# A change to a kernel

A Trainium2 kernel in raw Bass for eight cores. Each change is traced through the code before it is run; then its result is given, and at the end why.

## The inputs

From the reference program:

~~~python
kernel_name = 'mk_recurrent_d1_jaxref_1024_8783a4'
~~~

The reference program's inputs, by name, type and shape, before any split over the cores:

~~~text
L0_attn_x: float32 [8, 4096, 1024]
L0_attn_decay_logit: float32 [1024]
L0_attn_W: float32 [1024, 1024]
L0_attn_b: float32 [1024]
L0_attn_conv_w: float32 [1024, 1, 5]
L0_attn_conv_b: float32 [1024]
L0_ffn_cn_w1: float32 [1024, 1024]
L0_ffn_cn_b1: float32 [1024]
L0_ffn_cn_w2: float32 [1024, 512]
L0_ffn_cn_b2: float32 [512]
L0_ffn_cn_w3: float32 [512, 256]
L0_ffn_cn_b3: float32 [256]
L0_ffn_cn_w4: float32 [256, 1]
L0_ffn_cn_b4: float32 [1]
L0_ffn_gc_w1: float32 [1024, 512]
L0_ffn_gc_b1: float32 [512]
L0_ffn_gc_w2: float32 [512, 256]
L0_ffn_gc_b2: float32 [256]
L0_ffn_gc_w3: float32 [256, 1]
L0_ffn_gc_b3: float32 [1]
L0_ffn_adaptive_range: float32 [1]
~~~

## The kernel

This version passes the check below. Parts that the changes do not touch are left out, as marked.

~~~python
import numpy as np
from contextlib import ExitStack
import concourse.bass as bass
import concourse.mybir as mybir
from concourse.bass_utils import run_bass_kernel_spmd
F32 = mybir.dt.float32
BF16 = mybir.dt.bfloat16
AF = mybir.ActivationFunctionType
ALU = mybir.AluOpType
AX = mybir.AxisListType
P = 128
D = 1024
NCH = D // P
T = 4096
TT = 256
NT = T // TT
# ... lines 17 to 29 left out
SV_GB2 = 42
# ... lines 31 to 33 left out
SV = 88
def build_nc():
    nc = bass.Bass("TRN2", target_bir_lowering=False)
    xt = nc.dram_tensor("x_t", [NT, P, NCH * TT], F32, kind="ExternalInput").ap()
# ... lines 38 to 44 left out
    sv_h = nc.dram_tensor("svec", [P, SV], F32, kind="ExternalInput").ap()
    sr_h = nc.dram_tensor("srow", [1, 4], F32, kind="ExternalInput").ap()
    yt = nc.dram_tensor("y_t", [NT, P, NCH * TT], F32, kind="ExternalOutput").ap()
    scr = nc.dram_tensor("scr_stats", [NB * 2 * P], F32, kind="Internal").ap()
    uses = [0] * 8
    slot = {}
    held = [None] * 8
    def place(key, bank):
        slot[key] = (bank, uses[bank], held[bank])
# ... lines 54 to 60 stand in the diff
        place(("u", 0, j), (2 * j) % 6)
        place(("v", 0, j), (2 * j + 1) % 6)
    place(("l2", 0, 0, 0), 2)
    place(("l2", 0, 0, 1), 3)
    place(("l3", 0, 0), 4)
    place(("l4", 0, 0), 5)
    for d in range(4):
        place(("a", 0, d), d)
# ... lines 69 to 72 left out
    for k in range(NT):
# ... lines 74 to 78 left out
        place(("l2", k, 1, 0), 2)
        place(("l2", k, 1, 1), 3)
# ... lines 81 to 86 left out
        if k + 1 < NT:
            place(("l2", k + 1, 0, 0), 0)
            place(("l2", k + 1, 0, 1), 2)
        place(("l2", k, 2, 0), 1)
        place(("l2", k, 2, 1), 3)
# ... lines 92 to 97 left out
    with ExitStack() as ctx:
        e_ = ctx.enter_context
        def sb(name, shape, dt):
            return e_(nc.sbuf_tensor(name, shape, dt))
# ... lines 102 to 106 left out
        w2b = sb("w2b", [P, NCH, 512], BF16)
# ... lines 108 to 112 left out
        svec = sb("svec_s", [P, SV], F32)
        srb = sb("srb", [P, 4], F32)
        a_t = sb("a_t", [P, NCH], F32)
        a_s = sb("a_s", [P, NCH], F32)
        oma = sb("oma", [P, NCH], F32)
        bsum = sb("bsum", [P, NCH], F32)
        half_b = sb("half_b", [P, 2], F32)
        c0col = sb("c0col", [P, 1], F32)
        c1col = sb("c1col", [P, 1], F32)
# ... lines 122 to 127 stand in the diff
        bnst = sb("bnst", [P, 4, 2, 6], F32)
        sd = sb("sd", [P, NB], F32)
        stat = sb("stat", [P, NT, 2, 2], F32)
        mrT = [sb(f"mrT{i}", [P, 32], F32) for i in range(2)]
        rm = sb("rm", [P, NB], F32)
        rmsum = sb("rmsum", [P, 1], F32)
        MR = sb("MR", [P, 512], F32)
        xn = [sb(f"xn{i}", [P, NCH * TT], F32) for i in range(3)]
        xnb = [sb(f"xnb{i}", [P, NCH, TT + 4], BF16) for i in range(2)]
        scanb = sb("scanb", [P, NCH, TT], F32)
# ... lines 138 to 140 left out
        h1 = [sb(f"h1_{i}", [P, NCH, TT], BF16) for i in range(2)]
# ... lines 142 to 146 left out
        al2 = sb("al2", [P, TT], F32)
        be2 = sb("be2", [P, TT], F32)
        al3, be3 = kt
        sv_ = [sb(f"sret{i}", [P, NCH * TT], F32) for i in range(2)]
        Zb = sb("Zb", [P, NCH * TT], F32)
        Ss = sb("Ss", [P, NCH * TT], F32)
        xsum = sb("xsum", [P, 4, TT], BF16)
        xr = [sb(f"xr{i}", [P, NCH * TT], F32) for i in range(2)]
# ... lines 155 to 161 stand in the diff
            return t[:].rearrange("p (c t) -> p c t", c=NCH)
        def bl(t):
            return t[:].rearrange("p (b f) -> p b f", b=2)
        def by_tile(t):
            return t[:].rearrange("p (t b) -> p t b", b=2)
        def shared(k):
            return pre[:].rearrange("p a b t -> p (a b) t") if k == 0 else ct(Ss)
        s_small = sem("s_small")
# ... lines 170 to 182 left out
        s_xl = sem("s_xl")
        s_out = [sem(f"s_out{i}") for i in range(2)]
# ... lines 185 to 200 left out
        s_gd = sem("s_gd")
# ... lines 202 to 204 left out
        s_cast = sem("s_cast")
        s_halo = sem("s_halo")
# ... lines 207 to 214 left out
        s_h1 = [sem(f"s_h1_{i}") for i in range(3)]
# ... lines 216 to 221 left out
        s_ev = sem("s_ev")
        s_zm = sem("s_zm")
        s_out3 = sem("s_out3")
        s_tg = sem("s_tg")
        s_f2 = sem("s_f2")
        s_fin = sem("s_fin")
        block = e_(nc.Block())
        def emptied(key):
            if key == "gz":
                return s_gd, 2
# ... lines 232 to 234 left out
            if kind == "z":
                return s_gd, 1
# ... lines 237 to 242 left out
            if kind == "l2":
# ... lines 244 to 248 left out
            return s_ev, 4 * k + key[2] + 1
        @block.sync
        def _(sync):
            sync.dma_start(out=svec[:], in_=sv_h).then_inc(s_small, 16)
            sync.dma_start(out=srb[:], in_=sr_h.broadcast_to([P, 4])).then_inc(s_small, 16)
            def ring_load(i):
                if i >= 5:
                    sync.wait_ge(s_z, i - 4)
                sync.dma_start(out=ring[i % 5][:], in_=xr_h[i]).then_inc(s_rl[i % 5], 16)
            def x_load(k):
                sync.dma_start(out=xn[k % 3][:], in_=xt[k]).then_inc(s_x[k % 3], 16)
            def w_load(i):
                if i >= 2:
                    sync.wait_ge(s_wc, i - 1)
                sync.dma_start(out=sv_[i % 2][:], in_=wts_h[i]).then_inc(s_wst[i % 2], 16)
# ... lines 264 to 269 left out
            def mean_spread(k):
                sync.wait_ge(s_mr, 16 * (k - 1))
                sync.dma_start(out=ct(xn[k % 3]), in_=MR[:, 0:TT].unsqueeze(1).broadcast_to([P, NCH, TT])
# ... lines 273 to 285 left out
            ring_load(10)
            ring_load(11)
            w_load(3)
            for i in range(12, NT):
                ring_load(i)
            for h in range(2):
                sync.wait_ge(s_mrT, h + 1)
                dst = scr[h * 4096:(h + 1) * 4096].rearrange("(j i q) -> i j q", i=4, q=32)
# ... lines 294 to 300 stand in the diff
                    else:
                        sync.wait_ge(s_out3, k)
                    mean_spread(k + 2)
                if k + 3 < NT:
# ... lines 305 to 319 stand in the diff
            pool.memset(ident, 1.0).then_inc(s_id, 1)
            pool.wait_ge(s_id, 1)
            pool.affine_select(out=ident, in_=ident, pattern=[[1, P]], compare_op=ALU.is_equal, fill=0.0,
                               base=0, channel_multiplier=-1).then_inc(s_id, 1)
            pool.wait_ge(s_small, 32)
            for i in range(40):
                d = pool.affine_select(
                    out=diag[:, i, :],
                    in_=svec[:, SV_CW + i:SV_CW + i + 1].broadcast_to([P, P]),
# ... lines 329 to 331 left out
            def halo(k):
                if k + 1 < NT:
                    pool.wait_ge(s_xn, k + 2)
                    pool.tensor_copy(out=xnb[k % 2][:, :, TT + 2:TT + 4], in_=ct(xn[(k + 1) % 3])[:, :, 0:2])
                    if k >= 1:
                        pool.wait_ge(s_ev, 4 * k)
                    pool.tensor_copy(out=xnb[(k + 1) % 2][:, :, 0:2],
                                     in_=ct(xn[k % 3])[:, :, TT - 2:TT]).then_inc(s_halo, 1)
                else:
                    pool.wait_ge(s_ev, 4 * (k - 1))
                    pool.memset(xnb[k % 2][:, :, TT + 2:TT + 4], 0.0).then_inc(s_halo, 1)
            def add_x(k):
                pool.wait_ge(s_nm[k % 3], 16 * ((k - 2) // 3 + 1))
                pool.dma_start(out=xn[k % 3][:], in_=xt[k], accum_op=ALU.add).then_inc(s_xc[k % 3], 16)
            def add_residual(k):
                pool.wait_ge(s_fin, k + 1)
                pool.dma_start(out=xr[k % 2][:], in_=xt[k], accum_op=ALU.add).then_inc(s_xa[k % 2], 16)
            pool.memset(xnb[0][:, :, 0:2], 0.0)
            pool.wait_ge(s_r, 2)
            pool.dma_start(out=w2b[:], in_=w2_h).then_inc(s_w2, 16)
# ... lines 352 to 365 left out
        def _(act):
            act.wait_ge(s_small, 32)
            act.activation(out=a_t[:], in_=svec[:, SV_DL:SV_DL + 8], func=AF.Tanh, scale=0.5).then_inc(s_at, 1)
            def filled(key):
                b, before, _ = slot[key]
                act.wait_ge(s_full[b], before + 1)
                return pb[b]
            def root(g):
                a, b = 2 * GROUPS[g][0], 2 * GROUPS[g][-1] + 2
                act.wait_ge(s_ve, g + 1)
                act.activation(out=sd[:, a:b], in_=sd[:, a:b], func=AF.Sqrt).then_inc(s_sq, 1)
            def cast_x(k):
                act.wait_ge(s_xn, k + 1)
                act.activation(out=xnb[k % 2][:, :, 2:TT + 2], in_=ct(xn[k % 3]), func=AF.Copy).then_inc(s_cast, 1)
            def cast_scan(k):
                act.wait_ge(s_scan, k + 1)
                act.activation(out=svb[:], in_=scanb[:], func=AF.Copy).then_inc(s_sv, 1)
            def gelu_u(k, j):
                bank = filled(("u", k, j))
                for m in (0, 1):
                    act.activation(out=h1[1][:, 2 * j + m, :], in_=bank[:, m * TT:(m + 1) * TT], func=AF.Gelu,
                                   bias=svec[:, SV_B1 + 2 * j + m:SV_B1 + 2 * j + m + 1]).then_inc(s_h1[0], 1)
            def snap(k, j):
                act.wait_ge(s_sh, 4 * k + j + 1)
                if k >= 2:
                    act.wait_ge(s_uv, 4 * (k - 1) + j + 1)
                bank = pb[slot[("u", k, j)][0]]
                act.activation(out=shared(k)[:, 2 * j:2 * j + 2, :], in_=bank[:].rearrange("p (c t) -> p c t", c=2),
                               func=AF.Copy).then_inc(s_snap, 1)
            def keep_u(k, j):
                bank = filled(("u", k, j))
                if k >= 1:
                    act.wait_ge(s_pm, 8 * (k - 1) + 4 + j + 1)
                act.activation(out=Us[:, 2 * j:2 * j + 2, :], in_=bank[:].rearrange("p (c t) -> p c t", c=2),
                               func=AF.Copy).then_inc(s_ku, 1)
            def gelu_pre(k, c, j):
                n = 8 * k + 4 * (c - 1) + j
                act.wait_ge(s_pre, n + 1)
                for m in (0, 1):
                    act.activation(out=h1[0][:, 2 * j + m, :], in_=pre[:, n % 4, m, :], func=AF.Gelu,
                                   bias=svec[:, SV_B1 + 2 * j + m:SV_B1 + 2 * j + m + 1]).then_inc(s_h1[c], 1)
            def gelu2(k, c, d):
                bank = filled(("l2", k, c, d))
                for m in (0, 1):
                    e = 2 * d + m
                    act.activation(out=h2[c == 0][:, e, :], in_=bank[:, m * TT:(m + 1) * TT], func=AF.Gelu,
                                   bias=svec[:, SV_B2 + e:SV_B2 + e + 1]).then_inc(s_h2[c], 1)
            def gelu3(k, c):
                bank = filled(("l3", k, c))
                for m in (0, 1):
                    act.activation(out=h3[c == 0][:, m, :], in_=bank[:, m * TT:(m + 1) * TT], func=AF.Gelu,
                                   bias=svec[:, SV_B3 + m:SV_B3 + m + 1]).then_inc(s_h3[c], 1)
            def tanh_k(k, c):
                bank = filled(("l4", k, c))
                act.activation(out=tk[c][:], in_=bank[:, 0:TT], func=AF.Tanh, scale=0.5,
                               bias=half_b[:, 0:1]).then_inc(s_tk[c], 1)
            def evict(k, d):
                bank = filled(("a", k, d))
                if d == 0 and k >= 2:
                    act.wait_ge(s_fin, k - 1)
                for m in (0, 1):
                    e = 2 * d + m
                    a = act.activation(out=ct(sv_[k % 2])[:, e, :], in_=bank[:, m * TT:(m + 1) * TT],
                                       func=AF.Identity, bias=bsum[:, e:e + 1])
                a.then_inc(s_ev, 1)
            def tanh_out(k):
                act.wait_ge(s_out3, k + 1)
                act.activation(out=Zb[:], in_=Zb[:], func=AF.Silu).then_inc(s_tg, 1)
            act.wait_ge(s_set, 1)
            root(0)
            root(1)
            cast_x(0)
            root(2)
            for j in range(3):
                snap(0, j)
            gelu_u(0, 0)
            keep_u(0, 0)
            gelu_u(0, 1)
            keep_u(0, 1)
            snap(0, 3)
            root(3)
            for j in (2, 3):
                gelu_u(0, j)
                keep_u(0, j)
            root(4)
            cast_x(1)
            cast_scan(0)
            gelu2(0, 0, 0)
# ... lines 454 to 524 stand in the diff
            dve.tensor_scalar(out=a_s[:], in0=a_t[:], scalar1=0.5, scalar2=0.5, op0=ALU.mult, op1=ALU.add)
            dve.tensor_scalar(out=oma[:], in0=a_t[:], scalar1=-0.5, scalar2=0.5, op0=ALU.mult, op1=ALU.add)
            dve.wait_ge(s_small, 32)
            dve.scalar_tensor_tensor(out=bsum[:], in0=svec[:, SV_BATT:SV_BATT + 8], scalar=1.0,
                                     in1=svec[:, SV_CONVB:SV_CONVB + 8], op0=ALU.mult, op1=ALU.add)
            dve.tensor_scalar(out=half_b[:], in0=srb[:, 0:2], scalar1=0.5, scalar2=None, op0=ALU.mult)
            for cc in range(2):
                dve.tensor_copy(out=w4b[:, cc, :], in_=svec[:, SV_W4 + cc:SV_W4 + cc + 1].broadcast_to([P, P]))
                dve.tensor_copy(out=gw3b[:, cc, :], in_=svec[:, SV_G3 + cc:SV_G3 + cc + 1].broadcast_to([P, P]))
            dve.memset(ones_f[:], 1.0)
# ... lines 535 to 541 left out
            def stats(g):
                for i in GROUPS[g]:
                    dve.wait_ge(s_rl[i % 5], 16 * (i // 5 + 1))
                    for b in range(2):
                        for h in range(2):
                            n = dve.bn_stats(out=bnst[:, 2 * (i % 2) + b, h, :],
                                             in_=bl(ring[i % 5])[:, b, h * 512:(h + 1) * 512])
                n.then_inc(s_bn, 1)
                dve.wait_ge(s_bn, g + 1)
                for i in GROUPS[g]:
                    for b in range(2):
                        n = dve.bn_aggr(out=stat[:, i, :, b], in_=bnst[:, 2 * (i % 2) + b, :, :])
# ... lines 554 to 556 left out
                dve.tensor_scalar(out=by_tile(sd)[:, a:b, :], in0=stat[:, a:b, 1, :], scalar1=float(EPS),
                                  scalar2=None, op0=ALU.add).then_inc(s_ve, 1)
            def inverse(g):
                a, b = GROUPS[g][0], GROUPS[g][-1] + 1
                dve.wait_ge(s_sq, g + 1)
                dve.reciprocal(out=stat[:, a:b, 1, :], in_=by_tile(sd)[:, a:b, :]).then_inc(s_r, 1)
            def turn(h):
                dve.wait_ge(s_r, group_of(8 * h + 7) + 1)
                settle(dve.tensor_scalar(out=stat[:, 8 * h:8 * h + 8, 0, :], in0=stat[:, 8 * h:8 * h + 8, 0, :],
                                         scalar1=-1.0, scalar2=None, op0=ALU.mult))
                dve.transpose(out=mrT[h][:],
                              in_=stat[:, 8 * h:8 * h + 8, :, :].rearrange("p t s b -> p (t s b)")).then_inc(s_mrT, 1)
            def spread_out(k):
                dve.wait_ge(s_id, 2)
                dve.wait_ge(s_r, group_of(k) + 1)
                for b in range(2):
                    for s in range(2):
                        n = 4 * k + 2 * b + s
                        i = dve.tensor_scalar(out=spread[:, n * P:(n + 1) * P], in0=ident,
                                              scalar1=stat[:, k, s, b:b + 1], scalar2=None, op0=ALU.mult)
                i.then_inc(s_spread, 1)
            def normalise(k):
                if k < 2:
                    x4 = xn[k % 3][:].rearrange("p (c b q) -> p c b q", c=NCH, b=2)
                    dve.wait_ge(s_full[4 + k], slot[("mr", k)][1] + 1)
                    mr4 = pb[4 + k][:].rearrange("p (b s q) -> p b s q", b=2, s=2)
                    dve.wait_ge(s_x[k % 3], 16)
                    dve.tensor_sub(out=x4, in0=x4,
                                   in1=mr4[:, :, 0, :].unsqueeze(1).broadcast_to([P, NCH, 2, P])).then_inc(s_ln1, 1)
                    dve.wait_ge(s_ln1, k + 1)
                    dve.tensor_mul(out=x4, in0=x4,
                                   in1=mr4[:, :, 1, :].unsqueeze(1).broadcast_to([P, NCH, 2, P])).then_inc(s_xn, 1)
                else:
                    dve.wait_ge(s_xc[k % 3], 16 * ((k - 2) // 3 + 1))
                    dve.tensor_mul(out=ct(xn[k % 3]), in0=ct(xn[k % 3]),
                                   in1=MR[:, TT:2 * TT].unsqueeze(1).broadcast_to([P, NCH, TT])).then_inc(s_xn, 1)
            def pair_sum(k):
                dve.wait_ge(s_cast, k + 1)
# ... lines 595 to 598 left out
            def v_part(k, j):
# ... lines 600 to 604 left out
                dve.tensor_sub(out=Vs[:, 2 * j:2 * j + 2, :], in0=shared(k)[:, 2 * j:2 * j + 2, :],
                               in1=pb[b][:].rearrange("p (c t) -> p c t", c=2)).then_inc(s_uv, 1)
            def scan(k):
                dve.wait_ge(s_xn, max(k + 1, 2))
                if k >= 1:
                    dve.wait_ge(s_sv, k)
                    dve.wait_ge(s_car, k)
                for c in range(NCH):
                    s = dve.tensor_tensor_scan(
                        out=scanb[:, c, :], data0=a_s[:, c:c + 1].broadcast_to([P, TT]),
                        data1=ct(xn[k % 3])[:, c, :], initial=carry[:, c:c + 1], op0=ALU.mult, op1=ALU.add)
                s.then_inc(s_scan, 1)
                dve.wait_ge(s_scan, k + 1)
                dve.tensor_copy(out=carry[:], in_=scanb[:, :, TT - 1]).then_inc(s_car, 1)
            def scale_w(i):
                dve.wait_ge(s_wst[i % 2], 16 * (i // 2 + 1))
                for b in range(2):
                    c = 2 * i + b
                    w = dve.tensor_scalar(out=wtsb[:, c, :], in0=bl(sv_[i % 2])[:, b, :],
                                          scalar1=oma[:, c:c + 1], scalar2=None, op0=ALU.mult)
                w.then_inc(s_wc, 1)
            def pair(t):
                return t[:].unsqueeze(1).broadcast_to([P, 2, TT])
            def whole(t):
                return t[:].unsqueeze(1).broadcast_to([P, NCH, TT])
            def coupling(c):
                return dve.tensor_scalar(out=tk[c][:], in0=tk[c][:], scalar1=c1col[:], scalar2=c0col[:],
                                         op0=ALU.mult, op1=ALU.add)
            def cycle1(k):
                dve.wait_ge(s_tk[0], k + 1)
                settle(coupling(0))
                def mul(j):
                    n = 8 * k + j
                    dve.wait_ge(s_uv, 4 * k + j + 1)
                    if k >= 1:
                        dve.wait_ge(s_h1[2], 8 * (k - 1) + 2 * j + 2)
                    dve.tensor_mul(out=pre[:, n % 4, :, :], in0=pair(tk[0]),
                                   in1=Vs[:, 2 * j:2 * j + 2, :]).then_inc(s_pm, 1)
                def add(j):
# ... lines 644 to 649 left out
                for j in range(4):
                    if j + 1 < 4:
                        mul(j + 1)
                    add(j)
            def cycle2(k):
# ... lines 655 to 658 left out
                settle(dve.tensor_scalar(out=al2[:], in0=kt[0][:], scalar1=-1.0, scalar2=1.0,
                                         op0=ALU.mult, op1=ALU.add))
                def mul(j):
                    n = 8 * k + 4 + j
                    dve.wait_ge(s_h1[1], 8 * k + 2 * j + 2)
# ... lines 664 to 666 left out
                def add(j):
                    n = 8 * k + 4 + j
                    dve.wait_ge(s_pm, n + 1)
                    dve.tensor_add(out=pre[:, n % 4, :, :], in0=pre[:, n % 4, :, :],
                                   in1=Vs[:, 2 * j:2 * j + 2, :]).then_inc(s_pre, 1)
                mul(0)
                for j in range(4):
# ... lines 674 to 687 stand in the diff
                dve.tensor_mul(out=ct(x), in0=whole(be3), in1=ct(x)).then_inc(s_zm, 1)
                dve.wait_ge(s_zm, k + 1)
                dve.tensor_add(out=ct(Zb)[:, 0:2, :], in0=ct(Zb)[:, 0:2, :], in1=ct(x)[:, 4:6, :])
                dve.tensor_sub(out=ct(Zb)[:, 2:4, :], in0=ct(Zb)[:, 2:4, :], in1=ct(x)[:, 6:8, :])
# ... lines 692 to 709 stand in the diff
            stats(1)
            inverse(1)
            spread_out(1)
            normalise(0)
            dve.wait_ge(s_w1, 16)
            dve.tensor_add(out=wy[:], in0=w1b[:, 0:4, :], in1=w1b[:, 4:8, :]).then_inc(s_wy, 1)
            dve.wait_ge(s_wy, 1)
# ... lines 717 to 723 left out
            scan(0)
# ... lines 725 to 740 left out
            for g in range(7, 10):
                stats(g)
                inverse(g)
            turn(1)
            dve.wait_ge(s_r, len(GROUPS))
            settle(dve.tensor_mul(out=by_tile(rm), in0=stat[:, :, 0, :], in1=stat[:, :, 1, :]))
            dve.reduce_sum(out=rmsum[:], in_=rm[:], axis=AX.X)
# ... lines 748 to 756 stand in the diff
            dve.wait_ge(s_ga, 3)
            settle(dve.tensor_mul(out=tgf[:, 1:2], in0=tgf[:, 0:1], in1=srb[:, 2:3]))
            dve.tensor_scalar(out=c0col[:], in0=tgf[:, 1:2], scalar1=0.7, scalar2=0.1, op0=ALU.mult, op1=ALU.add)
            settle(dve.tensor_scalar(out=c1col[:], in0=srb[:, 2:3], scalar1=0.3, scalar2=None, op0=ALU.mult))
# ... lines 761 to 780 stand in the diff
                b, _, before = slot[key]
                if before is not None:
                    pe.wait_ge(*emptied(before))
                return pb[b], s_full[b]
# ... lines 785 to 794 stand in the diff
                bank, full = empty(("mr", k))
                pe.wait_ge(s_spread, k + 1)
                for n in range(4):
                    i = pe.matmul(out=bank[:, n * P:(n + 1) * P], lhsT=ones_f[:],
                                  rhs=spread[:, (4 * k + n) * P:(4 * k + n + 1) * P], start=True, stop=True)
                i.then_inc(full, 1)
            def product(bank, j, parts, first=True, whole_bank=False):
                for m in (0, 1):
                    e = slice((2 * j + m) * P, (2 * j + m + 1) * P)
                    for n, (w, x) in enumerate(parts):
                        i = pe.matmul(out=bank[:, m * TT:(m + 1) * TT], lhsT=w[:, e], rhs=x,
                                      start=(first and n == 0 and not (whole_bank and m == 1)),
                                      stop=(n == len(parts) - 1), skip_group_check=whole_bank)
                return i
            def y_net(k, j):
                bank, full = empty(("v", k, j))
                x = xnb[k % 2]
                product(bank, j, [(wy[:, n, :], x[:, c, 2:TT + 2]) for n, c in enumerate((0, 1, 6, 7))]
                        ).then_inc(full, 1)
            def s_net(k, j):
                bank, _ = empty(("u", k, j))
                if j == 0:
                    pe.wait_ge(s_xs, k + 1)
                product(bank, j, [(w1b[:, c, :], xsum[:, n, :]) for n, c in enumerate((0, 1, 6, 7))],
                        whole_bank=True).then_inc(s_sh, 1)
            def u_net(k, j):
                bank, full = pb[slot[("u", k, j)][0]], s_full[slot[("u", k, j)][0]]
# ... lines 822 to 838 stand in the diff
                    for cc in range(4):
                        if m == 0 and cc % 2 == 0:
                            pe.wait_ge(s_h2[c], 4 * k + cc + 2)
                        i = pe.matmul(out=bank[:, m * TT:(m + 1) * TT], lhsT=w3b[:, cc, m * P:(m + 1) * P],
                                      rhs=h2[c == 0][:, cc, :], start=(cc == 0), stop=(cc == 3))
                i.then_inc(full, 1)
            def layer4(k, c):
                bank, full = empty(("l4", k, c))
                for cc in range(2):
                    pe.wait_ge(s_h3[c], 2 * k + cc + 1)
                    i = pe.matmul(out=bank[:, 0:TT], lhsT=w4b[:, cc, :], rhs=h3[c == 0][:, cc, :],
                                  start=(cc == 0), stop=(cc == 1))
                i.then_inc(full, 1)
            def attention(k, e):
                key = ("a", k, e // 2)
                bank, full = empty(key) if e % 2 == 0 else (pb[slot[key][0]], s_full[slot[key][0]])
                if e == 0:
                    pe.wait_ge(s_sv, k + 1)
                    pe.wait_ge(s_halo, k + 1)
                o = bank[:, (e % 2) * TT:(e % 2 + 1) * TT]
                for c in range(NCH):
                    pe.matmul(out=o, lhsT=wtsb[:, c, e * P:(e + 1) * P], rhs=svb[:, c, :],
                              start=(c == 0), stop=False)
                for t in range(5):
                    i = pe.matmul(out=o, lhsT=diag[:, e * 5 + t, :], rhs=xnb[k % 2][:, e, t:t + TT],
                                  start=False, stop=(t == 4))
                if e % 2 == 1:
                    i.then_inc(full, 1)
            pe.wait_ge(s_set, 1)
            spread_rows(0)
            z_sum(0)
            spread_rows(1)
            z_sum(1)
            z_sum(2)
            pe.wait_ge(s_w1, 16)
            pe.wait_ge(s_wy, 1)
            pe.wait_ge(s_cast, 1)
            for j in range(3):
                y_net(0, j)
                s_net(0, j)
            pe.wait_ge(s_wx, 1)
            u_net(0, 0)
            u_net(0, 1)
            z_sum(3)
            y_net(0, 3)
            s_net(0, 3)
            u_net(0, 2)
            u_net(0, 3)
            for i in range(4, 7):
                z_sum(i)
            pe.wait_ge(s_w2, 16)
            layer2(0, 0)
            pe.wait_ge(s_w3, 16)
            layer3(0, 0)
            layer4(0, 0)
            for i in range(7, 12):
# ... lines 895 to 916 stand in the diff
            for m in range(4):
                for c in range(NCH):
# ... lines 919 to 925 stand in the diff
            for m in range(2):
                for c in range(4):
# ... lines 928 to 968 stand in the diff
    x = np.asarray(inputs["L0_attn_x"], dtype=np.float32)
    W = np.asarray(inputs["L0_attn_W"], dtype=np.float32)
    svec = np.zeros((P, SV), dtype=np.float32)
    def col_layout(v, nch):
        return np.ascontiguousarray(np.asarray(v, dtype=np.float32).reshape(nch, P).T)
    svec[:, SV_DL:SV_DL + 8] = col_layout(inputs["L0_attn_decay_logit"], 8)
    svec[:, SV_BATT:SV_BATT + 8] = col_layout(inputs["L0_attn_b"], 8)
    svec[:, SV_CONVB:SV_CONVB + 8] = col_layout(inputs["L0_attn_conv_b"], 8)
    svec[:, SV_B1:SV_B1 + 8] = col_layout(inputs["L0_ffn_cn_b1"], 8)
    svec[:, SV_B2:SV_B2 + 4] = col_layout(inputs["L0_ffn_cn_b2"], 4)
    svec[:, SV_B3:SV_B3 + 2] = col_layout(inputs["L0_ffn_cn_b3"], 2)
    svec[:, SV_GB1:SV_GB1 + 4] = col_layout(inputs["L0_ffn_gc_b1"], 4)
    svec[:, SV_GB2:SV_GB2 + 2] = col_layout(inputs["L0_ffn_gc_b2"], 2)
    cw = np.asarray(inputs["L0_attn_conv_w"], np.float32).reshape(D, 5)
    svec[:, SV_CW:SV_CW + 40] = cw.reshape(NCH, P, 5).transpose(1, 0, 2).reshape(P, 40)
    svec[:, SV_W4:SV_W4 + 2] = col_layout(inputs["L0_ffn_cn_w4"], 2)
    svec[:, SV_G3:SV_G3 + 2] = col_layout(inputs["L0_ffn_gc_w3"], 2)
# ... lines 986 to 992 left out
    common = {
# ... lines 994 to 1000 left out
        "svec": svec,
# ... lines 1002 to 1014 left out
    for r in res.results:
        yt = np.asarray(r["y_t"]).reshape(NT, P, NCH, TT).transpose(2, 1, 0, 3)
        outs.append(yt.reshape(D, T).T)
    out = np.stack(outs, axis=0)
    return np.ascontiguousarray(out).astype(np.float32)
~~~

## The check

Each version is built for the chip and then run in the instruction-level simulator with its race detector on. The run must end, and the outputs must be finite and agree with the reference within bounds. A version can fail by a data race, a semaphore race, a deadlock, NaN or inf, wrong values, a read of memory that it has not written, or a refusal by the build. The simulator fills memory that was never written with NaN and refuses most reads of bytes that still belong to an earlier tile.

## Change 1, to the kernel above

~~~diff
--- before.py
+++ after.py
@@ -54,7 +54,6 @@
         uses[bank] += 1
         held[bank] = key
     held[6] = ("z", 0)
-    held[7] = ("z", 1)
     place(("mr", 0), 4)
     place(("mr", 1), 5)
     for j in range(4):
@@ -122,6 +121,7 @@
         tgf = sb("tgf", [P, 2], F32)
         carry = sb("carry", [P, NCH], F32)
         ones_f = sb("ones_f", [P, P], F32)
+        sel = sb("sel", [P, 4], F32)
         gcvb = sb("gcvb", [P, NCH], BF16)
         gch1b = sb("gch1b", [P, 4], BF16)
         gch2b = sb("gch2b", [P, 2], BF16)
@@ -155,7 +155,7 @@
         pb = [e_(nc.psum_tensor(f"pb{i}", [P, 512], F32)) for i in range(8)]
         gw1b = sv_[1][:].bitcast(BF16).rearrange("p (c m) -> p c m", c=NCH)
         ring = [xr[0], xr[1], Zb, Ss, xn[2]]
-        z_row = scanb[0:1].rearrange("p c t -> p (c t)")
+        z_sb = scanb[:, 0, :]
         spread = scanb[:].rearrange("p c t -> p (c t)")
         ident = Us[:, 0, 0:P]
         def ct(t):
@@ -294,7 +294,7 @@
                 for i in range(4):
                     sync.dma_start(out=dst[i], in_=mrT[h][32 * i:32 * i + 32, :]).then_inc(s_scr, 16)
             mr_load(2)
-            for k in range(NT + 1):
+            for k in range(NT):
                 if k + 2 < NT:
                     if k == 0:
                         sync.wait_ge(s_z, 15)
@@ -305,15 +305,18 @@
                     mr_load(k + 3)
                 if k == NT - 1:
                     sync.wait_ge(s_out3, NT - 2)
-                    sync.dma_start(out=xn[(NT - 2) % 3 - 1][:], in_=xt[NT - 1]).then_inc(s_xl, 16)
-                if k == NT:
-                    sync.wait_ge(s_fin, NT)
-                elif k >= 1:
+                    sync.dma_start(out=xn[(NT - 3) % 3][:], in_=xt[NT - 1]).then_inc(s_xl, 16)
+                if k >= 1:
                     sync.wait_ge(s_xa[(k - 1) % 2], 16 * ((k - 1) // 2 + 1))
-                if k >= 1:
                     sync.dma_start(out=yt[k - 1], in_=xr[(k - 1) % 2][:]).then_inc(s_out[(k - 1) % 2], 16)
+            for h in range(2):
+                sync.wait_ge(s_fin, NT + h)
+                sync.dma_start(
+                    out=yt[NT - 1].rearrange("p (g h f) -> p g h f", g=2, h=2)[:, :, h, :],
+                    in_=xr[(NT - 1) % 2][:].rearrange("p (g h f) -> p g h f", g=2, h=2)[:, :, h, :]
+                ).then_inc(s_out[(NT - 1) % 2], 16)
             sync.wait_ge(s_out[0], 16 * (NT // 2))
-            sync.wait_ge(s_out[1], 16 * (NT // 2))
+            sync.wait_ge(s_out[1], 16 * (NT // 2 + 1))
         @block.gpsimd
         def _(pool):
             pool.dma_start(out=w1b[:], in_=w1_h).then_inc(s_w1, 16)
@@ -454,71 +457,75 @@
             gelu2(0, 0, 1)
             gelu3(0, 0)
             tanh_k(0, 0)
-            for g in range(5, 10):
+            for g in range(5, 8):
                 root(g)
             evict(0, 0)
             evict(0, 1)
+            root(8)
+            evict(0, 2)
+            root(9)
+            act.activation(out=gch2b[:, 0:1], in_=svec[:, SV_GB2:SV_GB2 + 1], func=AF.Gelu)
             bank = filled("g1")
             for m in range(4):
                 a = act.activation(out=gch1b[:, m:m + 1], in_=bank[:, m:m + 1], func=AF.Gelu,
                                    bias=svec[:, SV_GB1 + m:SV_GB1 + m + 1])
             a.then_inc(s_ga, 1)
-            evict(0, 2)
             bank = filled("g2")
             for m in range(2):
                 a = act.activation(out=gch2b[:, m:m + 1], in_=bank[:, m:m + 1], func=AF.Gelu,
                                    bias=svec[:, SV_GB2 + m:SV_GB2 + m + 1])
             a.then_inc(s_ga, 1)
-            evict(0, 3)
             bank = filled("g3")
             act.activation(out=tgf[:, 0:1], in_=bank[:, 0:1], func=AF.Tanh, scale=0.5,
                            bias=half_b[:, 1:2]).then_inc(s_ga, 1)
+            evict(0, 3)
             for k in range(NT):
-                gelu_pre(k, 1, 0)
+                for j in range(4):
+                    gelu_pre(k, 1, j)
                 if k >= 1:
                     evict(k, 0)
-                gelu_pre(k, 1, 1)
-                if k >= 1:
                     evict(k, 1)
-                gelu_pre(k, 1, 2)
-                gelu_pre(k, 1, 3)
-                if k >= 1:
-                    evict(k, 2)
                     if k + 1 < NT:
                         cast_x(k + 1)
                 gelu2(k, 1, 0)
                 gelu2(k, 1, 1)
                 gelu3(k, 1)
-                if k >= 1:
+                tanh_k(k, 1)
+                if k >= 1:
+                    evict(k, 2)
+                    tanh_out(k - 1)
                     evict(k, 3)
-                tanh_k(k, 1)
-                if k >= 1:
-                    tanh_out(k - 1)
                 if k + 1 < NT:
-                    for j in range(3):
+                    for j in range(4):
                         snap(k + 1, j)
+                    gelu_pre(k, 2, 0)
                     gelu_u(k + 1, 0)
-                    snap(k + 1, 3)
-                    gelu_u(k + 1, 1)
-                for j in range(4):
-                    gelu_pre(k, 2, j)
-                    if k + 1 < NT:
-                        keep_u(k + 1, j)
-                        if j < 2:
-                            gelu_u(k + 1, j + 2)
-                if k + 1 < NT:
+                    keep_u(k + 1, 0)
+                    gelu_pre(k, 2, 1)
+                    for j in range(1, 4):
+                        gelu_u(k + 1, j)
+                    keep_u(k + 1, 1)
+                    gelu_pre(k, 2, 2)
+                    gelu_pre(k, 2, 3)
                     gelu2(k + 1, 0, 0)
+                    keep_u(k + 1, 2)
+                    keep_u(k + 1, 3)
                     gelu2(k + 1, 0, 1)
                     cast_scan(k + 1)
-                gelu2(k, 2, 0)
+                    gelu3(k + 1, 0)
+                    gelu2(k, 2, 0)
+                    tanh_k(k + 1, 0)
+                else:
+                    for j in range(4):
+                        gelu_pre(k, 2, j)
+                    gelu2(k, 2, 0)
                 gelu2(k, 2, 1)
-                if k + 1 < NT:
-                    gelu3(k + 1, 0)
                 gelu3(k, 2)
-                if k + 1 < NT:
-                    tanh_k(k + 1, 0)
                 tanh_k(k, 2)
-            tanh_out(NT - 1)
+            for h in range(2):
+                act.wait_ge(s_out3, NT + h)
+                z = ct(Zb).rearrange("p (g h d) t -> p g h d t", g=2, h=2)[:, :, h, :, :]
+                act.activation(out=z, in_=z, func=AF.Silu).then_inc(s_tg, 1)
         @block.vector
         def _(dve):
             dve.wait_ge(s_at, 1)
@@ -674,14 +681,15 @@
                     if j + 1 < 4:
                         mul(j + 1)
                     add(j)
-            def rotate(k):
-                x = xn[k % 3]
+            def coefficients(k):
                 dve.wait_ge(s_tk[2], k + 1)
                 settle(coupling(2))
                 dve.tensor_mul(out=kt[0][:], in0=tk[2][:], in1=be2[:])
                 settle(dve.tensor_mul(out=kt[1][:], in0=tk[2][:], in1=al2[:]))
                 dve.tensor_sub(out=al3[:], in0=al2[:], in1=kt[0][:])
                 settle(dve.tensor_add(out=be3[:], in0=be2[:], in1=kt[1][:]))
+            def rotate(k):
+                x = xn[k % 3]
                 dve.tensor_mul(out=ct(Zb), in0=whole(al3), in1=ct(x))
                 dve.wait_ge(s_halo, k + 1)
                 dve.wait_ge(s_cast, k + 1)
@@ -692,18 +700,37 @@
                 dve.tensor_sub(out=ct(Zb)[:, 4:6, :], in0=ct(Zb)[:, 4:6, :], in1=ct(x)[:, 0:2, :])
                 dve.tensor_add(out=ct(Zb)[:, 6:8, :], in0=ct(Zb)[:, 6:8, :],
                                in1=ct(x)[:, 2:4, :]).then_inc(s_out3, 1)
+            def rotate_half(k, h):
+                x = xn[k % 3]
+                u, w = slice(2 * h, 2 * h + 2), slice(4 + 2 * h, 6 + 2 * h)
+                both = [ct(b).rearrange("p (g h d) t -> p g h d t", g=2, h=2)[:, :, h, :, :] for b in (Zb, x)]
+                def four(b):
+                    return b[:].unsqueeze(1).unsqueeze(1).broadcast_to([P, 2, 2, TT])
+                dve.tensor_mul(out=both[0], in0=four(al3), in1=both[1])
+                dve.wait_ge(s_halo, k + 1)
+                dve.wait_ge(s_cast, k + 1)
+                dve.tensor_mul(out=both[1], in0=four(be3), in1=both[1]).then_inc(s_zm, 1)
+                dve.wait_ge(s_zm, k + 1 + h)
+                first, second = (ALU.add, ALU.subtract) if h == 0 else (ALU.subtract, ALU.add)
+                dve.tensor_tensor(out=ct(Zb)[:, u, :], in0=ct(Zb)[:, u, :], in1=ct(x)[:, w, :], op=first)
+                dve.tensor_tensor(out=ct(Zb)[:, w, :], in0=ct(Zb)[:, w, :], in1=ct(x)[:, u, :],
+                                  op=second).then_inc(s_out3, 1)
+            def finish_half(k, h):
+                dve.wait_ge(s_tg, k + 1 + h)
+                dve.wait_ge(s_ev, 4 * k + 4)
+                g, s, x, o = [ct(b).rearrange("p (g h d) t -> p g h d t", g=2, h=2)[:, :, h, :, :]
+                              for b in (Zb, sv_[k % 2], xn[(k - 2) % 3], xr[k % 2])]
+                dve.tensor_mul(out=g, in0=g, in1=s).then_inc(s_f2, 1)
+                dve.wait_ge(s_f2, h + 1)
+                dve.wait_ge(s_xl, 16)
+                dve.wait_ge(s_out[k % 2], 16 * (k // 2))
+                dve.tensor_add(out=o, in0=g, in1=x).then_inc(s_fin, 1)
             def finish(k):
                 dve.wait_ge(s_tg, k + 1)
                 dve.wait_ge(s_ev, 4 * k + 4)
                 if k >= 2:
                     dve.wait_ge(s_out[k % 2], 16 * (k // 2))
-                if k + 1 < NT:
-                    dve.tensor_mul(out=xr[k % 2][:], in0=Zb[:], in1=sv_[k % 2][:]).then_inc(s_fin, 1)
-                else:
-                    dve.tensor_mul(out=Zb[:], in0=Zb[:], in1=sv_[k % 2][:]).then_inc(s_f2, 1)
-                    dve.wait_ge(s_f2, 1)
-                    dve.wait_ge(s_xl, 16)
-                    dve.tensor_add(out=xr[k % 2][:], in0=Zb[:], in1=xn[(NT - 2) % 3 - 1][:]).then_inc(s_fin, 1)
+                dve.tensor_mul(out=xr[k % 2][:], in0=Zb[:], in1=sv_[k % 2][:]).then_inc(s_fin, 1)
             stats(0)
             inverse(0)
             spread_out(0)
@@ -748,9 +775,7 @@
             dve.wait_ge(s_sv, 1)
             dve.wait_ge(s_car, 1)
             dve.wait_ge(s_z, NT)
-            for h in range(2):
-                i = dve.tensor_copy(out=z_row[:, h * 512:(h + 1) * 512], in_=pb[6 + h][0:1, :])
-            i.then_inc(s_gd, 1)
+            dve.tensor_copy(out=z_sb, in_=pb[6][:, 0:256]).then_inc(s_gd, 1)
             dve.wait_ge(s_full[4], slot["gz"][1] + 1)
             dve.tensor_scalar(out=gcvb[:], in0=pb[4][:, 0:8], scalar1=pb[4][:, 8:9], scalar2=float(1.0 / T),
                               op0=ALU.add, op1=ALU.mult).then_inc(s_gd, 1)
@@ -761,20 +786,24 @@
             for k in range(NT):
                 cycle1(k)
                 if k >= 1:
+                    coefficients(k - 1)
                     rotate(k - 1)
                 if k + 1 < NT:
                     pair_sum(k + 1)
                 cycle2(k)
                 if k + 1 < NT:
+                    scan(k + 1)
                     for j in range(4):
                         v_part(k + 1, j)
-                    scan(k + 1)
                 if k + 2 < NT:
                     normalise(k + 2)
                 if k >= 1:
                     finish(k - 1)
-            rotate(NT - 1)
-            finish(NT - 1)
+            coefficients(NT - 1)
+            rotate_half(NT - 1, 0)
+            rotate_half(NT - 1, 1)
+            finish_half(NT - 1, 0)
+            finish_half(NT - 1, 1)
         @block.tensor
         def _(pe):
             def empty(key):
@@ -785,10 +814,11 @@
             def z_sum(i):
                 pe.wait_ge(s_r, group_of(i) + 1)
                 for b in range(2):
-                    for h in range(2):
+                    for q in range(4):
                         n = 2 * i + b
-                        m = pe.matmul(out=pb[6 + h][0:1, :], lhsT=stat[:, i, 1, b:b + 1],
-                                      rhs=bl(ring[i % 5])[:, b, h * 512:(h + 1) * 512],
+                        m = pe.matmul(out=pb[6][32 * q:32 * q + 32, 0:256],
+                                      lhsT=stat[:, i, 1, b:b + 1].broadcast_to([P, 32]),
+                                      rhs=bl(ring[i % 5])[:, b, q * 256:(q + 1) * 256],
                                       start=(n == 0), stop=(n == NB - 1))
                 m.then_inc(s_z, 1)
             def spread_rows(k):
@@ -822,17 +852,19 @@
                 pe.wait_ge(s_snap, 4 * k + j + 1)
                 product(bank, j, [(w1b[:, c, :], xnb[k % 2][:, c, 2:TT + 2]) for c in range(2, 6)],
                         first=False, whole_bank=True).then_inc(full, 1)
+            def layer2_half(k, c, d):
+                bank, full = empty(("l2", k, c, d))
+                for m in (0, 1):
+                    e = 2 * d + m
+                    for cc in range(NCH):
+                        if e == 0 and cc % 2 == 0:
+                            pe.wait_ge(s_h1[c], 8 * k + cc + 2)
+                        i = pe.matmul(out=bank[:, m * TT:(m + 1) * TT], lhsT=w2b[:, cc, e * P:(e + 1) * P],
+                                      rhs=h1[c == 0][:, cc, :], start=(cc == 0), stop=(cc == NCH - 1))
+                i.then_inc(full, 1)
             def layer2(k, c):
-                for d in range(2):
-                    bank, full = empty(("l2", k, c, d))
-                    for m in (0, 1):
-                        e = 2 * d + m
-                        for cc in range(NCH):
-                            if e == 0 and cc % 2 == 0:
-                                pe.wait_ge(s_h1[c], 8 * k + cc + 2)
-                            i = pe.matmul(out=bank[:, m * TT:(m + 1) * TT], lhsT=w2b[:, cc, e * P:(e + 1) * P],
-                                          rhs=h1[c == 0][:, cc, :], start=(cc == 0), stop=(cc == NCH - 1))
-                    i.then_inc(full, 1)
+                layer2_half(k, c, 0)
+                layer2_half(k, c, 1)
             def layer3(k, c):
                 bank, full = empty(("l3", k, c))
                 for m in (0, 1):
@@ -895,22 +927,19 @@
                 z_sum(i)
             pe.wait_ge(s_wc, 4)
             pe.wait_ge(s_diag, 1)
-            attention(0, 0)
-            attention(0, 1)
+            for e in range(4):
+                attention(0, e)
             z_sum(12)
             z_sum(13)
-            attention(0, 2)
-            attention(0, 3)
-            for i in range(14, NT):
-                z_sum(i)
+            attention(0, 4)
+            attention(0, 5)
+            z_sum(14)
+            z_sum(15)
             bank, full = empty("gz")
             pe.wait_ge(s_gd, 1)
-            for c in range(NCH):
-                pe.matmul(out=bank[:, c:c + 1], lhsT=z_row[:, c * P:(c + 1) * P], rhs=ones_f[0:1, 0:1],
-                          start=True, stop=True)
+            for h in range(2):
+                pe.matmul(out=bank[:, h:NCH:2], lhsT=z_sb[:, h * P:(h + 1) * P], rhs=sel[:], start=True, stop=True)
             pe.matmul(out=bank[:, 8:9], lhsT=ones_f[:], rhs=rmsum[:], start=True, stop=True).then_inc(full, 1)
-            attention(0, 4)
-            attention(0, 5)
             bank, full = empty("g1")
             pe.wait_ge(s_gd, 2)
             pe.wait_ge(s_g1, 16)
@@ -919,7 +948,6 @@
                     i = pe.matmul(out=bank[:, m:m + 1], lhsT=gw1b[:, c, m * P:(m + 1) * P],
                                   rhs=gcvb[:, c:c + 1], start=(c == 0), stop=(c == NCH - 1))
             i.then_inc(full, 1)
-            attention(0, 6)
             bank, full = empty("g2")
             pe.wait_ge(s_ga, 1)
             pe.wait_ge(s_g2, 16)
@@ -928,41 +956,47 @@
                     i = pe.matmul(out=bank[:, m:m + 1], lhsT=gw2b[:, c, m * P:(m + 1) * P],
                                   rhs=gch1b[:, c:c + 1], start=(c == 0), stop=(c == 3))
             i.then_inc(full, 1)
-            attention(0, 7)
             bank, full = empty("g3")
             pe.wait_ge(s_ga, 2)
             for c in range(2):
                 i = pe.matmul(out=bank[:, 0:1], lhsT=gw3b[:, c, :], rhs=gch2b[:, c:c + 1],
                               start=(c == 0), stop=(c == 1))
             i.then_inc(full, 1)
+            attention(0, 6)
+            attention(0, 7)
             for k in range(NT):
-                if k >= 1:
-                    for e in range(6):
+                cut = [0, 4, 5, 6] if k + 1 < NT else [0, 4, 4, 4]
+                if k >= 1:
+                    for e in range(cut[0], cut[1]):
                         attention(k, e)
                 layer2(k, 1)
                 if k >= 1:
-                    attention(k, 6)
+                    for e in range(cut[1], cut[2]):
+                        attention(k, e)
                 layer3(k, 1)
                 if k >= 1:
-                    attention(k, 7)
+                    for e in range(cut[2], cut[3]):
+                        attention(k, e)
                 layer4(k, 1)
+                if k >= 1:
+                    for e in range(cut[3], NCH):
+                        attention(k, e)
                 if k + 1 < NT:
                     pe.wait_ge(s_cast, k + 2)
-                    for j in range(3):
+                    for j in range(4):
+                        s_net(k + 1, j)
+                    for j in range(4):
+                        u_net(k + 1, j)
+                    for j in range(4):
                         y_net(k + 1, j)
-                        s_net(k + 1, j)
-                    u_net(k + 1, 0)
-                    y_net(k + 1, 3)
-                    s_net(k + 1, 3)
-                    for j in range(1, 4):
-                        u_net(k + 1, j)
                     layer2(k + 1, 0)
-                layer2(k, 2)
+                layer2_half(k, 2, 0)
                 if k + 1 < NT:
                     layer3(k + 1, 0)
-                layer3(k, 2)
+                layer2_half(k, 2, 1)
                 if k + 1 < NT:
                     layer4(k + 1, 0)
+                layer3(k, 2)
                 layer4(k, 2)
     return nc
 def kernel(**inputs):
~~~

### Trace

1. Hunks in order.
- `held[7] = ("z", 1)` goes; bank 7 starts without a holder.
- `sel = sb("sel", [P, 4], F32)` is new.
- `z_row` (partition 0 of scanb) becomes `z_sb = scanb[:, 0, :]`, [128, 256].
- Sync: the store loop ends at NT-1; the last tile is stored in two halves on s_fin 16 and 17; s_out[1] ends at 16*9.
- ACT: the order of root, evict, the g1 to g3 activations, and the loop changes; one extra Gelu into gch2b; two half Silus.
- DVE: `coefficients` is split from `rotate`; `rotate_half` and `finish_half` are new; z copy is one instruction; scan moves before v_part.
- PE: z_sum writes four quadrants of pb[6]; gz uses `sel`; attention, s/u/y nets, layer2 halves are reordered.

2. z_sum. The output is `pb[6][32 * q:32 * q + 32, 0:256]`, with `lhsT=stat[:, i, 1, b:b + 1].broadcast_to([P, 32])`, so K=128, M=32, N=256. Output partitions start at 0, 32, 64, 96, and the rhs columns q*256 to q*256+255 cover 0 to 1023. Do the four groups that share one bank clear each other with `start=(n == 0)`? The Trainium skill's PSUM page says that trn2 clears the has_written bits over the bank times the quadrants written, so groups in different quadrants are independent. Each q owns one quadrant. After i=15 all 128 partitions of columns 0 to 255 are written, 32 equal rows per quadrant. This closes.

3. Copy out. `dve.tensor_copy(out=z_sb, in_=pb[6][:, 0:256]).then_inc(s_gd, 1)` follows `dve.wait_ge(s_z, NT)`, so all 16 sums are done. z_sb overlies scanb; `dve.wait_ge(s_sv, 1)` and `dve.wait_ge(s_car, 1)` show that scan 0 was cast and its carry copied. s_gd still rises once here, then once at gcvb. `pe.wait_ge(s_gd, 1)` precedes the gz product. This closes.

4. The gz product: `pe.matmul(out=bank[:, h:NCH:2], lhsT=z_sb[:, h * P:(h + 1) * P], rhs=sel[:], start=True, stop=True)`. K=128, M=128, N=4. For h=0 the outputs are columns 0, 2, 4, 6; for h=1 they are 1, 3, 5, 7. Channel chunk c=2q+h lies at quadrant q, half h, so column q of sel must pick one row of quadrant q, or average its 32 rows. The operands are both F32 and in SBUF; the shape is legal. The second start clears bits and not data, and neither product accumulates, so the interleaved columns are safe.

5. Who writes sel? The name is introduced by this diff, in the hunk with `sel = sb("sel", [P, 4], F32)`. The left-out lines are untouched and belong to a version in which this name did not exist as a buffer. The added lines hold one other occurrence, `rhs=sel[:]`. The vector hunks add no memset of sel; `dve.memset(ones_f[:], 1.0)` covers only ones_f. The Pool memsets write ident and the halo. The Pool affine_select calls write ident and diag, not sel. No DMA has sel as destination. Could an alias write it? sel is its own sb allocation, and no bitcast or rearrange refers to it. So its 16 bytes per partition are unwritten when PE reads them.

6. Effect of step 5. The simulator holds NaN there. Both h products read all 128 rows of sel, so all eight columns of gz come from unwritten bytes. They would pass into gcvb, g1, g2, g3, tgf, then c0col, `coupling`, and every output. The read is reached once z_sum(15) and the copy have run, before the main loop.

7. Is the prologue able to reach that read? ACT now runs root(5) to root(7), evict(0,0), evict(0,1), root(8), evict(0,2), root(9). evict(0,2) needs attention(0,4) and (0,5), which follow z_sum(12) and z_sum(13) on PE. z_sum(13) waits for `group_of(13) + 1` on s_r. If tile 13 were in group 9, root(9) would sit behind evict(0,2) and a cycle would form. GROUPS is left out. stats allots `bnst[:, 2 * (i % 2) + b` , so a group has at most two tiles, and ten groups for 16 tiles fit a last pair (14, 15). With that, root(8) suffices and PE goes on. The printed lines do not show a cycle here; it cannot be settled further.

8. The g chain: g1 waits for s_gd 2, ACT reads bank g1 after root(9), s_ga reaches 1, 2, 3 in order, and PE issues attention(0,6), (0,7) only after g3; evict(0,3) comes last on ACT. The extra Gelu into gch2b[:, 0:1] reads svec, loaded before s_small 32, and its value is replaced by the g2 gelus. This closes.

9. Main loop, k=0: PE issues s_net(1, 0..3), then u_net, then y_net. Could s_net(1,3) wait for a bank whose emptying needs a later y_net or keep_u? The former ACT order ran snap(k+1,3) before keep_u(k+1,0), so u3 did not wait for keep_u of u0. Whether it follows a v bank depends on place lines that are left out, so this possibility stays open.

10. Tail, k=15. s_out3 is 15 after rotate(14); the halves make it 16 and 17, and ACT waits for `NT + h`. s_zm waits are 16 and 17, s_tg likewise. Half h=0 covers chunks 0, 1, 4, 5: add then subtract; h=1 covers 2, 3, 6, 7: subtract then add, as rotate does. The residual load goes to xn[(16-3)%3]=xn[1], and finish_half reads xn[(15-2)%3]=xn[1]. s_fin is 15 after finish(14), then 16 and 17. s_out[1] gets seven stores plus two, which is 9 = 16//2+1. This closes.

11. Weighing. The unwritten `sel` is certain on every schedule and is met in the prologue. A cycle over banks in the loop is only possible and comes later. The forecast is that PE reads never-written SBUF in the gz matmul; if that read were let through, it would show as NaN in the gate and the outputs.

Verdict before the run: it reads memory that it has not written, or goes out of bounds (chance of passing: 2 in 100).

### Result

The version read memory that it had not written, or went out of bounds.

~~~text
RuntimeError: Attempt to read data for sbuf tensor sel (id: 27) accessed memory that's uninitialized
~~~

## Trying a fix

Step 5 of the trace found this fault: the tensor `sel` of the message is the operand `rhs=sel[:]` that no instruction writes. It needs a 1 at row 32*q of column q, which `ident[:, 0:P:32]` holds before `Us` is reused.

~~~diff
--- before.py
+++ after.py
@@ -734,4 +734,6 @@
             stats(0)
             inverse(0)
+            dve.wait_ge(s_id, 2)
+            dve.tensor_copy(out=sel[:], in_=ident[:, 0:P:32])
             spread_out(0)
             stats(1)
~~~

The copy fills all four columns, so output column 2*q+h receives row 32*q of `z_sb`, half h. It precedes `spread_out(0)`, whose increment of `s_spread` the Tensor engine awaits before gz and before `keep_u(0, 0)` can overwrite `ident`. No count changes. The main risk is a hidden bank cycle in the reordered loop, since its place lines are left out; that leaves success likely. Chance of passing: 86 in 100.

The patched version passed the check.

The run confirms that the selector was the only fault the check meets, with the reordered prologue, loop and tail left whole; it was not run on a chip. The patch cures the fault and gives up no part of the change; `spread_out(0)` already waited for `s_id` 2. "It needs a 1 at row 32*q" is too narrow: the 32 rows of a quadrant are equal, so any one row, or their average, would serve.

## Why change 1 failed

The rule that decides the case is the check's own: most reads of memory that was never written are refused, and this matmul's read of `sel` is one of them. Before the change the gz product took `rhs=ones_f[0:1, 0:1]`, which `dve.memset(ones_f[:], 1.0)` fills, so no selector was needed.

A chip would be harmed too: the code gives the selector no defined value, so all eight gate sums would depend on leftover SBUF bytes (not run).

The trace in hindsight. Step 5 decided it, by listing the writers and finding none. Step 4 had already worked out what each column must hold, and the repair's stride of 32 agrees.

Step 6's spread of NaN through `gcvb` into the outputs was not run, because the read itself was refused.

Steps 7 and 9 left two possible cycles open, since `GROUPS` and several `place` lines are left out; step 7's last pair (14, 15) was a guess. The patched version has the same ACT and PE order and passed, so neither deadlocks in the simulator. That pass also covers the tail counts of step 10.

To carry over. When a change adds a buffer and an instruction that reads it, find the instruction that writes it under that name and the order that puts the write before the first read.
